# A change to a kernel

A Trainium2 kernel in raw Bass. Each change is traced through the code before it is run; then its result is given, and at the end why.

## The inputs

The reference program's inputs, by name, type and shape:

~~~text
L0_attn_x: float32 [4, 1024, 128]
L0_attn_qkv_w: float32 [384, 128]
L0_attn_temperature: float32 [16, 1, 1]
L0_attn_proj_w: float32 [128, 128]
L0_attn_proj_b: float32 [128]
L0_ffn_weight_q: int8 [128, 128]
L0_ffn_weight_scale: float32 [128]
L0_ffn_bias: float32 [128]
L1_attn_Wq: float32 [128, 128]
L1_attn_Wk: float32 [128, 128]
L1_attn_Wv: float32 [128, 128]
L1_attn_q_gamma: float32 [8]
L1_attn_q_beta: float32 [8]
L1_attn_k_gamma: float32 [8]
L1_attn_k_beta: float32 [8]
L1_attn_Wo: float32 [128, 128]
L1_attn_bo: float32 [128]
L1_ffn_w_gate: int32 [384, 128]
L1_ffn_w_up: int32 [384, 128]
L1_ffn_w_down: int32 [128, 384]
~~~

## The kernel

This version passes the check below. Parts that the changes do not touch are left out, as marked.

~~~python
from contextlib import ExitStack
import numpy as np
import concourse.bass as bass
from concourse import mybir
ALU = mybir.AluOpType
ACT = mybir.ActivationFunctionType
AX = mybir.AxisListType
F32 = mybir.dt.float32
F32R = mybir.dt.float32r
BF16 = mybir.dt.bfloat16
I32 = mybir.dt.int32
I8 = mybir.dt.int8
P = 128
B, S, C = 4, 1024, 128
H, D = 16, 8
GH = 4
GB = H // GH
HR = P // GH
SR = HR // 2
HALF = 512
NH2 = S // HALF
KT = S // P
TC = HALF // P
# ... lines 24 to 26 left out
PARTS = 2
PRODUCTS = PARTS * PARTS
SLOTS = 3
PS = 8
KB = 4
VB = 4
BK = HALF // 32
ACC, SIDE = 6, 7
# ... lines 35 to 38 left out
BOUND = 60.0
# ... lines 40 to 44 left out
NP = len(PASSES)
# ... lines 46 to 69 left out
STEPS = []
# ... lines 71 to 73 left out
NS = len(STEPS)
HOLDS = [[s for s in range(NS) if p_ in [x[0] for x in STEPS[s][1]]] for p_ in range(NP)]
FIRST, LAST_STEP = [x[0] for x in HOLDS], [x[-1] for x in HOLDS]
STEPS = [(*x, FIRST[x[0]] == s, LAST_STEP[x[0]] == s) for s, x in enumerate(STEPS)]
# ... lines 78 to 103 left out
FIRST_KEYS = [("prep", 1, "pe", "qkT", 1), ("prep", 1, "dve", "scale_q", 0), ("prep", 1, "pe", "qkT", 0)]
def lanes():
# ... lines 106 to 109 left out
        if PASSES[p][3] == GB - 1 and p < NP - 1:
            turns += [(None, p, "dve", "yT", p), (None, p, "pe", "proj", p)]
    return {"p": FIRST_KEYS + [u for c in range(2, NCH) for u in unit("prep", c)],
            "m": [u for c in range(NCH) for u in unit("mid", c)] + unit("last", NCH - 2),
# ... lines 114 to 120 stand in the diff
tm - m p m < <m < <mmmpm < mp <m mp <m mp m tm <t t <mm
<mp <m <mmp mm - <pmm pp |mm <mm mm |m |pm tm - <m - m <p mm <mm
m p <m p < <mmpm p m |t <tm t | <mm mtp | <mp <mm < mt m
tt <m <llm mlmm <mm <mmm |l |ml m pm ppm m <mm <l t <lm <lmm <lm p |lm
lm l < mm < l <m l <l <pl <llt <p t <tll <mmp mm mp <l <mp mm
p m m |t <mm <mmp mm m < pmp mp pm mp <m <m <mmp ttm m tm <m
# ... lines 127 to 143 left out
    assert all(next(x, None) is None for x in left.values())
# ... lines 145 to 148 left out
    for name, c, e, what, k in [x for items in SIDE_ORDER for x in items]:
# ... lines 150 to 153 left out
FILL = number_fills()
def slot_of(name, c, what, k):
    for s, items in enumerate(SIDE_ORDER):
        for x in items:
            if (x[0], x[1], x[3], x[4]) == (name, c, what, k):
                return s
    assert (name, c) in (("prep", 0), ("prep", 1), ("last", NCH - 1)), (name, c, what, k)
    return -1 if name == "prep" else NS + 1
def check_order():
    for p, (layer, b, qh, g) in enumerate(PASSES):
        job = ("prep", "mid")[layer]
# ... lines 165 to 172 left out
class Chain:
    def __init__(self, eng, sem):
        self.eng, self.sem, self.n = eng, sem, 0
    def step(self, ins):
        self.n += 1
        ins.then_inc(self.sem, 1)
        return self.n
    def need(self):
        self.eng.wait_ge(self.sem, self.n)
    def link(self, ins):
        self.step(ins)
        self.need()
def bc(ap, shape):
    return ap.to_broadcast(shape)
def rsqrt_first(v, ch, y, x, t):
    ch.link(v.tensor_scalar(y.bitcast(I32), x.bitcast(I32), -0.5, float(RSQRT_SEED), ALU.mult, ALU.add))
    ch.link(v.scalar_tensor_tensor(out=t, in0=y, scalar=-RSQRT_STEP, in1=y, op0=ALU.mult, op1=ALU.mult))
    ch.link(v.tensor_tensor(t, t, x, ALU.mult))
    ch.link(v.scalar_tensor_tensor(out=y, in0=t, scalar=RSQRT_STEP * 2.38924456, in1=y, op0=ALU.add, op1=ALU.mult))
def rsqrt_second(v, ch, y, x, t):
    root = 0.375 ** 0.5
    ch.link(v.scalar_tensor_tensor(out=t, in0=y, scalar=root, in1=y, op0=ALU.mult, op1=ALU.mult))
    ch.link(v.tensor_tensor(t, t, x, ALU.mult))
    ch.link(v.scalar_tensor_tensor(out=t, in0=t, scalar=-1.25 / root, in1=t, op0=ALU.add, op1=ALU.mult))
    ch.link(v.scalar_tensor_tensor(out=y, in0=t, scalar=1.875, in1=y, op0=ALU.add, op1=ALU.mult))
def program(nc, a, ctx):
    sb = lambda n, s, d: ctx.enter_context(nc.sbuf_tensor(n, s, d))
    sem = lambda n: ctx.enter_context(nc.semaphore(n))
    parts_dram = nc.dram_tensor("parts_scratch", (2, 2, B, GB * P, S), F32, kind="Internal").ap()
# ... lines 202 to 210 stand in the diff
    w_hid = sb("w_hid", [P, 2, HID], F32R)
    w_down = sb("w_down", [P, HID], F32)
    vecs = sb("vecs", [P, 4, C], F32)
    small = sb("small", [P, H + 4 * D], F32)
    temp = small[:, 0:H]
    gb = small[:, H:H + 4 * D].rearrange("p (n u d) -> p n u d", n=2, u=2)
    rope = sb("rope", [P, KT, 2, D], F32)
    rot = sb("rot", [P, 3, KT, 2, D], F32)
    ident = sb("ident", [P, P], F32)
    ident_b = sb("ident_b", [P, P], BF16)
    q_st = sb("q_st", [P, KB, HALF], F32R)
    k_st = sb("k_st", [P, KB, S], F32R)
# ... lines 223 to 228 left out
    far = sb("far", [P, 2], I32)
# ... lines 230 to 236 left out
    xT = sb("xT", [P, 2, HALF], F32)
    th_end = [xT[:, n, :] for n in range(2)]
    warm = sb("warm", [P, HALF], BF16)
    job = {}
    for name in ("prep", "mid"):
        job[name] = {
            "qkv": sb(f"{name}_qkv", [P, TC, 3 * C], F32),
            "qk": sb(f"{name}_qk", [P, TC, 2 * C], F32), "st": sb(f"{name}_st", [P, 3, TC * 32], F32),
            "part": sb(f"{name}_part", [P, 2, PARTS, HALF], F32R),
        }
    tok = {}
    for name in ("mid", "last"):
        y12 = sb(f"{name}_y12", [P, 2, TC, C], F32)
        tok[name] = {
            "st": sb(f"{name}_tok", [P, 7, 2 * TC], F32), "bn": sb(f"{name}_bn", [P, TC, 6], F32),
# ... lines 252 to 257 stand in the diff
    yTp = sb("yTp", [P, PARTS, HALF], F32R)
    cst = sb("cst", [P, 3, 2 * H], F32)
    yo = sb("yo", [P, TC, C], F32)
    xq = sb("xq", [P, TC, C], BF16)
    xqT = sb("xqT", [P, HALF], BF16)
    hT = sb("hT", [P, NJ, HALF], F32)
    w_hid_i = hT[:].bitcast(I32).rearrange("p j s -> p (j s)")[:, 0:3 * HID].rearrange("p (n c) -> p n c", n=3)
    th = sb("th", [P, 2, HALF], F32)
# ... lines 266 to 278 stand in the diff
    v_in, more_v_in = sem("v_in"), sem("more_v_in")
    scores_ready = sem("scores_ready")
    probs_ready = sem("probs_ready")
    masked = sem("masked")
    sums_ready = sem("sums_ready")
    sums_turned = sem("sums_turned")
# ... lines 285 to 291 stand in the diff
    end_shift, end_norm_act, out_act = sem("end_shift"), sem("end_norm_act"), sem("out_act")
    named = lambda what: {n: sem(f"{n}_{what}") for n in job}
    qkv_copied = sem("qkv_copied")
    v_stored = named("v_stored")
    qk_ready = named("qk_ready")
    parts_ready = sem("parts_ready")
    parts_out = {n: [sem(f"{n}_{x}_out") for x in ("q", "k")] for n in job}
    second_k_out = sem("second_k_out")
    own = {n: sem(f"{n}_own") for n in ("prep", "mid", "last", "turn")}
    xq_ready = sem("xq_ready")
    bias_added = sem("bias_added")
    attn_ready, norm_ready = sem("attn_ready"), {n: sem(f"{n}_norm") for n in tok}
    tanh_ready, out_ready, y_out = sem("tanh_ready"), sem("out_ready"), sem("y_out")
    row_scores, row_read, shift_made = sem("row_scores"), sem("row_read"), sem("shift_made")
# ... lines 306 to 312 stand in the diff
    PAIR = 2 * P
    pair = lambda h: slice(h * PAIR, (h + 1) * PAIR)
    tiles = lambda h: slice(2 * h, 2 * h + 2)
    TURN_BANK, DOWN_BANK = (4, 5), (ACC, SIDE, 0, 1)
    HOLD = (5, 18, 2, 2, 6)
    th_of = lambda j: th[:, 0, :] if j == 0 else th_end[j - 1]
    tiles_of = lambda c: slice((c % NH2) * TC, (c % NH2 + 1) * TC)
    def chunks_needed(layer, b, qh):
        return b * NH2 + (NH2 if layer == 0 else qh + 1)
    def first_rows(eng, p, u, dst, y):
        part = job["prep"]["part"][p * HR:(p + 1) * HR, u, y % PARTS if u else y // PARTS, :]
        eng.dma_start(dst[y:P:PRODUCTS, p, 0:HALF].bitcast(F32), part.bitcast(F32)).then_inc(rows_in[p], 16)
    def parts_sent(eng, name, u, n):
        pools = (name, u) == ("prep", 1) and n > 1
        eng.wait_ge(parts_out[name][u], 16 * PARTS * (n - pools))
        if pools:
            eng.wait_ge(second_k_out, 16 * PARTS)
    def wait_copied(eng, name, c):
        if (name, c) in (("prep", 0), ("prep", 1)):
            eng.wait_ge(qkv_copied, c + 1)
        else:
            eng.wait_ge(side_read, FILL[name, c, "qkv", TC - 1] + 1)
    def send_parts(eng, name, c, u):
        if (name, c) == ("prep", 0):
            eng.wait_ge(parts_ready, 2 - u)
        else:
            eng.wait_ge(side_read, FILL[name, c, "qkT", u] + 1)
        view = parts_dram[layer_job.index(name), u, c // NH2].rearrange("(r y) s -> r y s", y=PRODUCTS)
        for p in range(PARTS):
            y = slice(p, PRODUCTS, PARTS) if u else slice(p * PARTS, (p + 1) * PARTS)
            eng.dma_start(view[:, y, (c % NH2) * HALF:(c % NH2 + 1) * HALF],
                         bc(buffers(name, c)["part"][:, u, p, :].bitcast(F32).unsqueeze(1), [P, PARTS, HALF])
                         ).then_inc(second_k_out if (name, c, u) == ("prep", 1, 1) else parts_out[name][u], 16)
    block = ctx.enter_context(nc.Block())
    @block.sync
    def _(sp):
        def load_x(c):
            if c >= 2:
                wait_copied(sp, "prep", c - 2)
            sp.dma_start(xT[:, c % 2, :], a["xT"][:, c * HALF:(c + 1) * HALF]).then_inc(x_in[c % 2], 16)
        def rows(p, u, dst, cols, done):
            layer, b, qh, g = PASSES[p]
            sp.dma_start(dst.bitcast(F32), parts_dram[layer, u, b, g * P:(g + 1) * P, cols]).then_inc(done, 16)
        def load_rows(p):
# ... lines 357 to 359 left out
            if p >= KB:
                sp.wait_ge(scores_ready, 2 * (LAST_STEP[p - KB] + 1))
# ... lines 362 to 366 left out
        def store_out(c):
            if c == NCH - 1:
                for h in range(2):
                    sp.wait_ge(*((out_act, 1) if h else (out_ready, c + 1)))
                    sp.dma_start(a["out"][c * HALF + h * PAIR:c * HALF + (h + 1) * PAIR, :].rearrange("(t p) c -> p t c", p=P),
                                 yo[:, tiles(h), :]).then_inc(y_out, 16)
                return
# ... lines 374 to 379 stand in the diff
                         (w_ffn8[:], a["w0_ffn"]), (w_hid_i[:, 0, :], a["w_gate"]),
                         (w_hid_i[:, 1, :], a["w_up"]),
                         (w_hid_i[:, 2, :].rearrange("p (j c) -> p j c", j=NJ),
                          a["w_down"].rearrange("(j p) c -> p j c", p=P)),
                         (vecs[:].rearrange("p n c -> p (n c)"), a["vecs"].partition_broadcast(P)),
                         (rope[:].rearrange("p t a d -> p t (a d)"), a["rope"].rearrange("(t p) a -> p t a", p=P))):
            sp.dma_start(dst, src).then_inc(late_in, 16)
# ... lines 387 to 395 stand in the diff
        far_scores = sp.value_load(far_any[0:1, 0:1], min_val=0, max_val=1)
        sp.wait_ge(side_read, FILL["prep", 1, "qkT", 1] + 1)
        for y in range(PRODUCTS):
            sp.dma_start(k_st[y:P:PRODUCTS, 0, HALF:S].bitcast(F32),
                         job["mid"]["part"][0:P // PRODUCTS, 1, y % PARTS, :].bitcast(F32)).then_inc(more_rows_in, 16)
# ... lines 401 to 405 left out
        def shift_rows(p):
            sp.wait_ge(shift_copied, p + 1)
            sp.dma_start(shift_dram.rearrange("r (t q) -> (r t) q", q=P), shiftT[:]).then_inc(shift_out, 16)
            sp.wait_ge(shift_out, p * 16 + 16)
            for h in range(GH):
                sp.dma_start(shift_st[h * HR:h * HR + PARTS, p % 2, :].bitcast(F32),
                             shift_dram[h * PARTS:(h + 1) * PARTS, :]).then_inc(shift_in, 16)
        todo = [(first_slot(p), 0, "shifts", p, None) for p in range(NP)]
# ... lines 414 to 426 left out
        todo.sort(key=lambda x: x[:2])
# ... lines 428 to 452 left out
    def _(pool):
# ... lines 454 to 475 left out
        def add_bias(p):
            layer, b, qh, g = PASSES[p]
            c = b * NH2 + qh
            if p == GB - 1:
                pool.wait_ge(late_in, 16 * NLATE)
                pool.wait_ge(x_first_in, 16)
            elif p == 2 * GB - 1:
                pool.wait_ge(x_rest_in, 16 * (NCH - 1))
            if layer:
                pool.wait_ge(side_filled, FILL["mid", c, "normT", 0] + 1)
            g_.tensor_tensor(x_all[:, c, :, :], x_all[:, c, :, :], bc(vecs[:, 3 * layer, :].unsqueeze(1), [P, TC, C]),
                             ALU.add).then_inc(bias_added, 1)
        def mask(s):
# ... lines 489 to 496 left out
        pool.wait_ge(qkv_copied, 1)
        pool.sem_inc(v_stored["prep"], 1)
        pool.wait_ge(pool_consts, 4)
        copy_v(0, slice(0, TC)).then_inc(v_in, 1)
        store_v("prep", 1)
        pool.wait_ge(v_stored["prep"], 2)
        copy_v(0, slice(TC, KT)).then_inc(more_v_in, 1)
        g_.memset(v_st[:, 1:VB], 0.0).then_inc(pool_consts, 1)
        g_.memset(future[:], 0.0).then_inc(pool_consts, 1)
        pool.wait_ge(pool_consts, 6)
        g_.memset(v_st[:, 1:VB:2, :, :, SR + D:SR + D + 1], 1.0).then_inc(pool_consts, 1)
        g_.memset(v_st[:, 2, :, :, D:D + 1], 1.0).then_inc(pool_consts, 1)
# ... lines 509 to 519 stand in the diff
            todo.append((max([LAST_STEP[p - VB] + 3 if p >= VB else 0] + [s + 1 for s in got]), 2, "load", p))
        for name in job:
            for c in range(2 if name == "prep" else 0, NCH):
                todo.append((slot_of(name, c, "qkv", TC - 1) + 1, 1, name, c))
        todo += [(FIRST[p - 1], 3, "bias", p) for p in range(GB - 1, NP, GB)]
        todo.sort(key=lambda x: x[:2])
        for _, _, what, n in todo:
            if what == "bias":
# ... lines 528 to 533 stand in the diff
                store_v(what, n)
    @block.scalar
    def _(act):
        def tanh(c, j):
# ... lines 538 to 569 stand in the diff
            for pr in range(2):
                k = 2 * s + pr
                act.wait_ge(scores_ready, k + 1)
                nc.scalar.activation(probs[:, k % PS, :, 0:w], slot(k)[:, :, 0:w], ACT.Exp).then_inc(probs_ready, 1)
# ... lines 574 to 584 left out
        for t in range(2, TC):
            scaled(t, tok["last"]["y1"][:, t, :], ps[:, t, 0:P]).then_inc(end_norm_act, 1)
        for h in range(2):
            act.wait_ge(end_turned, h + 1)
            nc.scalar.activation(yTp[:, 0, pair(h)], ps[:, TURN_BANK[h], 0:PAIR], ACT.Copy).then_inc(end_high, 1)
        for j in range(NJ):
            act.wait_ge(end_filled, 2 * j + 1)
            nc.scalar.activation(th_of(j), ps[:, 2 * j, :], ACT.Tanh, scale=0.5 / 127).then_inc(tanh_ready, 1)
# ... lines 593 to 598 left out
    def _(pe):
        mm, tp = nc.tensor.matmul, nc.tensor.transpose
        def turn4(src, dst, idn):
            for t in range(TC):
                last_ = tp(dst[:, t * P:(t + 1) * P], src(t), idn[:])
            return last_
# ... lines 605 to 607 left out
        def quarters(dst, src, w, first=True, last=True):
            for n in range(P // HR):
                row = slice(n * HR, (n + 1) * HR)
                last_ = mm(dst[row, :], src[:, row], w, start=first, stop=last)
            return last_
        def down(k):
            for j in range(NJ):
                last_ = quarters(side[:, k * P:(k + 1) * P], hT[:, j, k * P:(k + 1) * P], w_down[:, j * P:(j + 1) * P],
                                 j == 0, j == NJ - 1)
            return last_
        def end():
# ... lines 619 to 629 left out
            for t in range(TC):
                pe.wait_ge(*((end_norm, t + 1) if t < 2 else (end_norm_act, t - 1)))
                last_ = tp(ps[:, TURN_BANK[t // 2], t % 2 * P:(t % 2 + 1) * P], tok["last"]["y1"][:, t, :], ident[:])
                if t % 2:
                    last_.then_inc(end_turned, 1)
            hold(HOLD[2], 0)
            part = lambda u, j, n: mm(ps[:, 2 * j + u, :], w_hid[:, u, j * P:(j + 1) * P], yTp[:, n, :],
# ... lines 637 to 641 left out
            for u in range(2):
                part(u, 0, 1).then_inc(end_filled, 1)
            for j in range(1, NJ):
                for u in range(2):
                    part(u, j, 0)
                    part(u, j, 1).then_inc(end_filled, 1)
# ... lines 648 to 650 left out
            for j in range(NJ):
                pe.wait_ge(h_ready, j + 1)
                for t in range(TC):
                    if j == 0 and t >= 2:
                        residual(t)
                    last_ = mm(ps[:, DOWN_BANK[t], 0:P], hT[:, j, t * P:(t + 1) * P],
                               w_down[:, j * P:(j + 1) * P], start=False, stop=(j == NJ - 1))
                    if j == NJ - 1:
                        last_.then_inc(end_down, 1)
                for _ in range(HOLD[3 + j] if j < NJ - 1 else 0):
# ... lines 661 to 668 stand in the diff
                    pe.wait_ge(late_consts, 1)
                pe.wait_ge(attn_ready, k // GB + 1)
                for t in range(TC):
                    last_ = quarters(side[:, t * P:(t + 1) * P], attn[:, t * P:(t + 1) * P], w_out[:, layer, :])
            elif what == "normT":
                pe.wait_ge(norm_ready[lane(name, c)], norm_number(name, c))
                last_ = turn4(lambda t: x_all[:, c, t, :] if name == "mid" else tok[lane(name, c)]["y1"][:, t, :], side, ident)
            elif what == "xqT":
                pe.wait_ge(xq_ready, c + 1)
                last_ = turn4(lambda t: xq[:, t, :], side_b, ident_b)
            elif what == "ffn":
                for t in range(TC):
                    last_ = mm(side[:, t * P:(t + 1) * P], xqT[:, t * P:(t + 1) * P], w_ffn[:], start=True, stop=True)
            elif what == "qkv":
                src = xT[:, c % 2] if name == "prep" else yT
                if name == "prep" and k == 0:
                    pe.wait_ge(x_in[c % 2], c // 2 * 16 + 16)
                last_ = quarters(side[:, 0:3 * C], src[:, k * P:(k + 1) * P], w_qkv[0 if name == "prep" else 1])
            elif what == "qkT":
                pe.wait_ge(qk_ready[name], 2 * c + 2 - k)
                last_ = turn4(lambda t: buffers(name, c)["qk"][:, t, k * C:(k + 1) * C], side, ident)
            elif what in ("gate", "up"):
                for n in range(PARTS):
                    last_ = mm(side, w_hid[:, 0 if what == "gate" else 1, k * P:(k + 1) * P], yTp[:, n, :],
                               start=(n == 0), stop=(n == PARTS - 1))
            elif what == "down":
                last_ = down(k)
            last_.then_inc(side_filled, 1)
        def scores(k, shifted):
# ... lines 698 to 704 stand in the diff
                pe.wait_ge(more_rows_in, 16 * PRODUCTS)
            if k % 2 == 0 and tiles_[0][0:2] == (1, TC):
                pe.wait_ge(second_rows_in, 16)
            if k >= SLOTS:
                pe.wait_ge(probs_ready, k - SLOTS + 1)
            for p, kt, lo, at, n in tiles_:
                for e in range(2):
                    h = k % 2 * 2 + e
                    row = slice(h * HR, (h + 1) * HR)
                    last_ = mm(slot(k)[:, e, at:at + n], k_st[row, p % KB, kt * P:(kt + 1) * P],
                               q_st[row, p % KB, lo:HALF], start=True, stop=not shifted)
                    if shifted:
                        row = slice(h * HR, h * HR + PARTS)
                        last_ = mm(slot(k)[:, e, at:at + n], ones_st[row, :], shift_st[row, p % 2, lo:HALF], start=False, stop=True)
            last_.then_inc(scores_ready, 1)
        def sums(s):
# ... lines 721 to 732 left out
            for x, (p, kt, lo, at, n) in enumerate(tiles_):
                for h in range(GH):
                    last_ = mm(acc[HR * h:HR * (h + 1), lo:HALF], v_st[:, p % VB, kt, h, :],
                               probs[:, (2 * s + h // 2) % PS, h % 2, at:at + n], start=FIRST[p] == s and p % 2 == 0 and x == 0,
                               stop=LAST_STEP[p] == s and p % 2 == 1 and x == len(tiles_) - 1, skip_group_check=True)
            last_.then_inc(sums_ready, 1)
        def shifts(p):
# ... lines 740 to 743 left out
            if p == 0:
                pe.wait_ge(more_rows_in, 16 * PRODUCTS)
# ... lines 746 to 749 left out
            for r in range(NR):
# ... lines 751 to 755 left out
                for kh in range(-(-keys // HALF)):
                    w = min(HALF, keys - kh * HALF)
                    last_ = mm(ps[:, 2 * (r % 2) + kh, 0:w], q_st[row, p % KB, t * P:(t + 1) * P],
                               k_st[row, p % KB, kh * HALF:kh * HALF + w], start=True, stop=True)
                last_.then_inc(row_scores, 1)
            pe.wait_ge(shift_made, p + 1)
            tp(ps[:, 4, 0:P], shift_parts[:].bitcast(F32).rearrange("p z h a t -> p (z h a t)"), ident[:]).then_inc(shiftT_ps, 1)
            pe.wait_ge(shift_in, 64 * (p + 1))
        def keep_warm(n, bank):
# ... lines 765 to 811 stand in the diff
            end()
        with pe.If(far_scores < 1):
            steps(False)
# ... lines 815 to 817 left out
    def _(dve):
        v = nc.vector
        tt, ts, stt = v.tensor_tensor, v.tensor_scalar, v.scalar_tensor_tensor
        chain = {n: Chain(dve, own[n]) for n in own}
        cc = Chain(dve, sem("consts_own"))
        shift_chain = Chain(dve, shift_own)
        def first_consts():
# ... lines 825 to 843 stand in the diff
            ch.link(ts(far[:, 1:2], m[:, 1:2], BOUND, None, ALU.is_gt))
            ch.link(tt(far_any[:], far[:, 0:1], far[:, 1:2], ALU.max))
            dve.sem_inc(flags_made, 1)
        def later_consts(what, k):
            ch = cc
            full, half = [P, KT, 2, D], [P, KT, 2, D // 2]
            by_pos = lambda n, j: gb[:, n, :, j].unsqueeze(1)
# ... lines 851 to 856 left out
            elif what == "centre":
                heads = w_qkv[1][:, 0:2 * C].rearrange("p (h d) -> p h d", d=D)
                mean = cst[:, 2, :]
# ... lines 860 to 876 left out
        def layernorm(name, what, src, dst, done=None):
            ch, s_, bn = chain[name], tok[name]["st"], tok[name]["bn"]
# ... lines 879 to 882 left out
            elif what == "ln_aggr":
# ... lines 884 to 886 left out
                mv = s_[:, 0, :].rearrange("p (t a) -> p t a", a=2)
# ... lines 888 to 898 left out
        def rows_norm(name, c, what):
            j, ch = buffers(name, c), chain[name]
            qk, sq, out, s_ = j["qkv"][:, :, 0:2 * C], j["sq"], j["qk"], j["st"]
            if (name, c) == ("prep", 0):
                qk = ps[:, 0:TC, 0:2 * C]
            n = TC * (2 if name == "prep" else 2 * H)
            if name == "prep":
                by = lambda x: x.rearrange("p t (u c) -> p t u c", c=C)
                per = lambda k: s_[:, k, 0:n].rearrange("p (t u) -> p t u", u=2)
                wide = [P, TC, 2, C]
            else:
                by = lambda x: x.rearrange("p t (h d) -> p t h d", d=D)
                per = lambda k: s_[:, k, 0:n].rearrange("p (t h) -> p t h", t=TC)
                wide = [P, TC, 2 * H, D]
# ... lines 913 to 1035 left out
        def read(name, c, what, k):
            fill = FILL[name, c, what, k]
# ... lines 1038 to 1045 left out
            elif what == "normT" and name == "last":
                ch = chain[lane(name, c)]
                ch.link(v.tensor_copy(yTp[:, 0, :], side))
                tt(yTp[:, 1, :], side, yTp[:, 0, :].bitcast(F32), ALU.subtract).then_inc(side_read, 1)
            elif what == "normT":
                v.tensor_copy(yT[:], side).then_inc(side_read, 1)
            elif what == "xqT":
                v.tensor_copy(xqT[:], side_b).then_inc(side_read, 1)
            elif what == "ffn":
                ch, y2, xs = chain[name], tok[name]["y2"], tok[name]["st"][:, 5, 0:TC]
                for t in range(TC):
                    op = stt(out=y2[:, t, :], in0=side_t[:, t, :], scalar=xs[:, t:t + 1], in1=vecs[:, 1, :],
                             op0=ALU.mult, op1=ALU.mult)
                    op.then_inc(side_read, 1) if t == TC - 1 else ch.step(op)
                ch.need()
                got()
            elif what == "qkv":
# ... lines 1063 to 1066 left out
                v.tensor_copy(job[name]["qkv"][:, k, :], side[:, 0:3 * C]).then_inc(side_read, 1)
                if k == TC - 1:
                    got()
            elif what == "qkT":
                part, ch = buffers(name, c)["part"], chain[name]
                if k == 1 and c and (name, c) != ("prep", 1):
                    for u in range(2):
                        parts_sent(dve, name, u, c)
                if k == 1 and (name, c) == ("mid", 0):
                    for u in range(2):
# ... lines 1077 to 1083 stand in the diff
                    stt(out=part[:, 0, 1, :], in0=side, scalar=tcol, in1=part[:, 0, 0, :].bitcast(F32), op0=ALU.mult,
                        op1=ALU.subtract).then_inc(side_read, 1)
                else:
                    ch.link(v.tensor_copy(part[:, k, 0, :], side))
                    tt(part[:, k, 1, :], side, part[:, k, 0, :].bitcast(F32), ALU.subtract).then_inc(side_read, 1)
            elif what == "gate":
                v.tensor_copy(gate_sb[:, k % 2, :], side).then_inc(side_read, 1)
            elif what == "up":
                dve.wait_ge(tanh_ready, c * NJ + (k + 1))
                chain[lane(name, c)].link(stt(out=th[:, k % 2, :], in0=th[:, k % 2, :], scalar=1.0, in1=gate_sb[:, k % 2, :], op0=ALU.add, op1=ALU.mult))
                stt(out=hT[:, k, :], in0=side, scalar=0.5 / 127 ** 3, in1=th[:, k % 2, :], op0=ALU.mult,
                    op1=ALU.mult).then_inc(side_read, 1)
            elif what == "down":
                b = tok[lane(name, c)]
                tt(b["y2"][:, k, :], side_t[:, k, :], b["y1"][:, k, :], ALU.add).then_inc(side_read, 1)
                if k == TC - 1:
                    got()
        def shifts(p):
# ... lines 1102 to 1117 left out
            tt(shift_parts[:, 0, :, 1, :], m, shift_parts[:, 0, :, 0, :].bitcast(F32),
               ALU.subtract).then_inc(shift_made, 1)
            dve.wait_ge(shiftT_ps, p + 1)
            ch.link(v.tensor_copy(shiftT[:], ps[0:GH * PARTS * TC, 4, 0:P]))
            dve.sem_inc(shift_copied, 1)
# ... lines 1123 to 1147 stand in the diff
            for s in range(NS + 1):
                if shifted:
                    for p in range(NP):
                        if first_slot(p) == s:
                            shifts(p)
                units([x for x in SIDE_ORDER[s] if x not in FIRST_KEYS])
# ... lines 1154 to 1158 left out
        for n, ch in chain.items():
# ... lines 1160 to 1163 left out
def rope_table():
    pos = np.arange(S, dtype=np.float32)[:, None]
    di = np.arange(0, D, 2, dtype=np.float32) / np.float32(D)
    theta = pos * np.exp(-di * np.float32(np.log(10000.0)), dtype=np.float32)
    cos = np.repeat(np.cos(theta), 2, axis=1)
# ... lines 1169 to 1174 stand in the diff
    import concourse.bacc as bacc
    from concourse.bass_utils import run_bass_kernel_spmd as run
    g = {k: np.asarray(v) for k, v in inputs.items()}
# ... lines 1178 to 1184 stand in the diff
        "w_gate": g["L1_ffn_w_gate"].T, "w_up": g["L1_ffn_w_up"].T, "w_down": g["L1_ffn_w_down"].T,
        "vecs": np.concatenate([g["L0_attn_proj_b"], g["L0_ffn_weight_scale"], g["L0_ffn_bias"], g["L1_attn_bo"]]),
        "small": np.concatenate([g["L0_attn_temperature"].reshape(H), g["L1_attn_q_gamma"], g["L1_attn_k_gamma"],
                                 g["L1_attn_q_beta"], g["L1_attn_k_beta"]]),
        "rope": rope_table(),
    }
    arrays = {k: np.ascontiguousarray(v) for k, v in arrays.items()}
# ... lines 1192 to 1199 left out
~~~

## The check

Each version is built for the chip and then run in the instruction-level simulator with its race detector on. The run must end, and the outputs must be finite and agree with the reference within bounds. A version can fail by a data race, a semaphore race, a deadlock, NaN or inf, wrong values, a read of memory that it has not written, or a refusal by the build. The simulator fills memory that was never written with NaN and refuses most reads of bytes that still belong to an earlier tile.

## Change 1, to the kernel above

~~~diff
--- before.py
+++ after.py
@@ -114,7 +114,7 @@
             "l": [u for c in range(NCH - 2) for u in unit("last", c)],
             "c": unit("consts", 0), "t": turns}
 ORDER = """
-p p p - - - - <pc c <cp < p - <pp - pp |tc < <p pp
+- - - - - p p p <pcc <cp < p - <pp - pp |tc < <p pp
 < <p < <p - <p - <p < pp <p <p |ttp |p |tm mmmm < <pmm m p
 - <m < |mmm <mm m | |mmm tm - m - <m - <m mm <mpmm < <mm pm
 < <mp < <m t <tm t <mm <mpmm <m mm |p mmp mm <m |mm - |m |mpm p
@@ -202,9 +202,10 @@
     shift_dram = nc.dram_tensor("shift_scratch", (GH * PARTS, HALF), F32, kind="Internal").ap()
     x_all = sb("x_all", [P, NCH, TC, C], F32)
     v_all = sb("v_all", [P, 2, 2, KT, C], F32)
-    w_cols = sb("w_cols", [P, 6 * C + 4], F32)
-    w_qkv = [w_cols[:, 0:3 * C], w_cols[:, 3 * C + 4:6 * C + 4]]
-    tcol = w_cols[:, 3 * C:3 * C + 1]
+    w_cols = sb("w_cols", [P, 6 * C + 8], F32)
+    w_qkv = [w_cols[:, 0:3 * C], w_cols[:, 3 * C + 8:6 * C + 8]]
+    tcol, first_tcol = w_cols[:, 3 * C:3 * C + 1], w_cols[:, 3 * C + 1:3 * C + 2]
+    low_q, sign_q, low_k, sign_k = [w_cols[:, 3 * C + n:3 * C + n + 1] for n in range(2, 6)]
     w_out = sb("w_out", [P, 2, C], F32)
     w_ffn8 = sb("w_ffn8", [P, C // 4], I32)
     w_ffn = sb("w_ffn", [P, C], BF16)
@@ -252,6 +253,9 @@
             "y1": y12[:, 0], "y2": y12[:, 1], "both": y12,
         }
     job["prep"]["sq"] = job["prep"]["qk"]
+    first_qk = job["prep"]["qkv"][:].rearrange("p t c -> p (t c)")[:, 0:TC * 2 * HR * PRODUCTS].rearrange(
+        "p (t u f y) -> p t u f y", t=TC, u=2, y=PRODUCTS)
+    first_sign = job["mid"]["part"][:, 0, :, :]
     job["mid"]["sq"] = tok["mid"]["both"][:].rearrange("p a t c -> p (a t c)").rearrange("p (t c) -> p t c", t=TC)
     yT = sb("yT", [P, HALF], F32)
     squares = attn[:, 0:C]
@@ -266,13 +270,13 @@
     gate_sb = sb("gate_sb", [P, 2, HALF], F32)
     ps = ctx.enter_context(nc.psum_tensor("ps", [P, 8, HALF], F32))
     acc, side = ps[:, ACC, :], ps[:, SIDE, :]
-    head_bank = {1: ps[:, TC, :], 0: ps[:, TC + 1, :]}
+    FIRST_BANK, V_BANK = (5, 4), 5
     side_b = side.bitcast(BF16)[:, 0:HALF]
     def slot(k):
         q = k % SLOTS
         return ps[:, 2 * q:2 * q + 2, :]
     w_in, small_in, late_in = sem("w_in"), sem("small_in"), sem("late_in")
-    x_first_in, x_rest_in, head_copied = sem("x_first_in"), sem("x_rest_in"), sem("head_copied")
+    x_first_in, x_rest_in = sem("x_first_in"), sem("x_rest_in")
     pool_consts, flags_made, late_consts = sem("pool_consts"), sem("flags_made"), sem("late_consts")
     rows_in = [sem(f"rows_in{n}") for n in range(KB)]
     more_rows_in, second_rows_in = sem("more_rows_in"), sem("second_rows_in")
@@ -285,7 +289,8 @@
     side_filled, side_read = sem("side_filled"), sem("side_read")
     x_in = [sem(f"x_in{n}") for n in range(2)]
     warm_ready, head_qkv, norms_ready = sem("warm_ready"), sem("head_qkv"), sem("norms_ready")
-    tcol_made, head_high = sem("tcol_made"), sem("head_high")
+    tcol_made, first_scaled, first_turned = sem("tcol_made"), sem("first_scaled"), sem("first_turned")
+    first_signed, first_made = sem("first_signed"), sem("first_made")
     head_turned, end_filled, h_ready, end_down = sem("head_turned"), sem("end_filled"), sem("h_ready"), sem("end_down")
     end_attn, end_proj, end_norm, end_turned = sem("end_attn"), sem("end_proj"), sem("end_norm"), sem("end_turned")
     end_high, end_low = sem("end_high"), sem("end_low")
@@ -306,7 +311,8 @@
     shiftT_ps, shift_copied, shift_own = sem("shiftT_ps"), sem("shift_copied"), sem("shift_own")
     shift_out, shift_in = sem("shift_out"), sem("shift_in")
     POOL_CONSTS = 11
-    WARM = (10, 4, 0, 22, 7)
+    HEAD_SQUARES = 2
+    WARM = (8, 7)
     NLATE = 9
     layer_job = ("prep", "mid")
     buffers = lambda name, c: job["mid" if (name, c) == ("prep", 1) else name]
@@ -374,6 +380,8 @@
             sp.wait_ge(out_ready, c + 1)
             sp.dma_start(a["out"][c * HALF:(c + 1) * HALF, :].rearrange("(t p) c -> p t c", p=P), yo[:]).then_inc(y_out, 16)
         load_x(0)
+        sp.wait_ge(w_in, 16)
+        sp.wait_ge(x_in[0], 16)
         load_x(1)
         for dst, src in ((w_qkv[1], a["w1_qkv"]),
                          (w_out[:, 0, :], a["w0_proj"]), (w_out[:, 1, :], a["w1_out"]),
@@ -387,9 +395,6 @@
         load_x(2)
         for u, dst in ((1, k_st), (0, q_st)):
             sp.wait_ge(parts_ready, 2 - u)
-            for y in range(PRODUCTS // 2):
-                first_rows(sp, 0, u, dst, y)
-        for u, dst in ((1, k_st), (0, q_st)):
             for y in range(PRODUCTS):
                 first_rows(sp, 1, u, dst, y)
         sp.wait_ge(flags_made, 1)
@@ -509,11 +514,10 @@
         g_.affine_select(out=future[:], in_=future[:], compare_op=ALU.is_ge, fill=-1e38, base=0,
                          pattern=[[-1, P]], channel_multiplier=1).then_inc(pool_consts, 1)
         g_.tensor_copy(ident_b[:], ident[:]).then_inc(pool_consts, 1)
-        send_parts(pool, "prep", 1, 1)
         pool.wait_ge(pool_consts, 10)
         g_.memset(shift_parts[:].bitcast(F32), 0.0).then_inc(pool_consts, 1)
         g_.memset(ones_st[:].bitcast(F32), 1.0).then_inc(pool_consts, 1)
-        todo = [(s + 1, 0, "mask", s) for s in range(NS) if STEPS[s][3]]
+        todo = [(slot_of("prep", 1, "qkT", 1) + 1, 0, "send", 1)] + [(s + 1, 0, "mask", s) for s in range(NS) if STEPS[s][3]]
         for p in range(1, NP):
             layer, b, qh, g = PASSES[p]
             got = [slot_of(layer_job[layer], c, "qkv", TC - 1) for c in range(chunks_needed(layer, b, qh))]
@@ -528,6 +532,8 @@
                 add_bias(n)
             elif what == "mask":
                 mask(n)
+            elif what == "send":
+                send_parts(pool, "prep", n, 1)
             elif what == "load":
                 load_v(n)
             else:
@@ -538,32 +544,30 @@
             act.wait_ge(side_read, FILL["last", c, "gate", j] + 1)
             nc.scalar.activation(th[:, j % 2, :], gate_sb[:, j % 2, :], ACT.Tanh, scale=0.5 / 127).then_inc(tanh_ready, 1)
         def head():
-            act.dma_start(w_cols[:, 0:3 * C + 1], a["w0_qkv"]).then_inc(w_in, 16)
+            act.dma_start(w_cols[:, 0:3 * C + 6], a["w0_qkv"]).then_inc(w_in, 16)
             act.dma_start(small[:], a["small"].partition_broadcast(P)).then_inc(small_in, 16)
-            def square(c, t):
-                for u in range(2):
-                    done = 2 * (c * TC + t) + u
-                    if done:
-                        act.wait_ge(norms_ready, done)
-                    nc.scalar.activation(squares, ps[:, c * TC + t, u * C:(u + 1) * C], ACT.Square,
-                                         accum_out=buffers("prep", c)["st"][:, 0, 2 * t + u:2 * t + u + 1]).then_inc(norms_ready, 1)
+            def square(n, src, sums_):
+                if n:
+                    act.wait_ge(norms_ready, n)
+                nc.scalar.activation(squares, src, ACT.Square, accum_out=sums_).then_inc(norms_ready, 1)
+            act.wait_ge(head_qkv, 1)
             for t in range(TC):
-                act.wait_ge(head_qkv, t + 1)
-                square(0, t)
-            nc.scalar.activation(v_all[:, 0, 0, tiles_of(0), :], ps[:, 0:TC, 2 * C:3 * C], ACT.Copy).then_inc(qkv_copied, 1)
+                square(t, ps[:, ACC, t * P:(t + 1) * P], job["prep"]["st"][:, 0, 2 * t:2 * t + 1])
+            act.wait_ge(head_qkv, 3)
+            nc.scalar.activation(v_all[:, 0, 0, tiles_of(0), :], ps[:, V_BANK, :].rearrange("p (t c) -> p t c", t=TC),
+                                 ACT.Copy).then_inc(qkv_copied, 1)
             for t in range(TC):
-                if t == TC - 1:
+                act.wait_ge(head_qkv, 4 + t)
+                for u in range(2 if t < HEAD_SQUARES else 0):
+                    square(TC + 2 * t + u, ps[:, t, u * C:(u + 1) * C], job["mid"]["st"][:, 0, 2 * t + u:2 * t + u + 1])
+                if t == HEAD_SQUARES:
                     act.wait_ge(tcol_made, 1)
-                    act.wait_ge(head_turned, 2)
-                    nc.scalar.activation(job["prep"]["part"][:, 0, 0, :], head_bank[0], ACT.Copy, scale=tcol).then_inc(head_high, 1)
-                act.wait_ge(head_qkv, TC + t + 1)
-                square(1, t)
-                nc.scalar.activation(buffers("prep", 1)["qkv"][:, t, :], ps[:, TC + t, 0:3 * C], ACT.Copy).then_inc(
-                    head_copied if t < TC - 1 else qkv_copied, 1)
-            for u, dst in ((1, k_st), (0, q_st)):
-                act.wait_ge(parts_ready, 2 - u)
-                for y in range(PRODUCTS // 2, PRODUCTS):
-                    first_rows(act, 0, u, dst, y)
+                    for u in (1, 0):
+                        act.wait_ge(first_turned, 2 - u)
+                        nc.scalar.activation(first_sign[:, u, :], ps[:, FIRST_BANK[u], :], ACT.Copy,
+                                             scale=(sign_q, sign_k)[u]).then_inc(first_signed, 1)
+                op = nc.scalar.activation(job["mid"]["qkv"][:, t, :], ps[:, t, 0:3 * C], ACT.Copy)
+            op.then_inc(qkv_copied, 1)
         head()
         for s in range(NS):
             p, tiles_, w, m, first, last = STEPS[s]
@@ -661,8 +665,7 @@
                     mm(ps[:, SIDE, 0:P], warm[:, 0:P], warm[:, 0:P], start=False, stop=False)
         def stage(name, c, what, k):
             fill = FILL[name, c, what, k]
-            if fill:
-                pe.wait_ge(side_read, fill)
+            pe.wait_ge(*((side_read, fill) if fill else (parts_ready, 2)))
             if what == "proj":
                 layer, b, qh, g = PASSES[k]
                 if k == GB - 1:
@@ -698,7 +701,7 @@
             s, tiles_ = k // 2, STEPS[k // 2][1]
             for p in dict.fromkeys(x[0] for x in tiles_):
                 if k % 2 == 0 and FIRST[p] == s:
-                    pe.wait_ge(rows_in[p % KB], 32 * (p // KB + 1) + (32 * PRODUCTS - 32 if p % KB < 2 else 0))
+                    pe.wait_ge(*((first_made, 2) if not p else (rows_in[p % KB], 32 * (p // KB + 1) + {0: -32, 1: 32 * PRODUCTS - 32}.get(p % KB, 0))))
                     if shifted:
                         shifts(p)
             if k % 2 == 0 and tiles_[0][0:2] == (0, TC):
@@ -765,47 +768,57 @@
             for _ in range(n):
                 mm(ps[:, bank, :], warm[:, 0:P], warm[:], start=True, stop=True)
         pe.wait_ge(warm_ready, 1)
-        keep_warm(WARM[0], SIDE)
+        keep_warm(WARM[0], 0)
         pe.wait_ge(w_in, 16)
-        for c in range(2):
-            pe.wait_ge(x_in[c], 16)
+        pe.wait_ge(x_in[0], 16)
+        for n, bank in enumerate((ACC, SIDE, V_BANK)):
             for t in range(TC):
-                mm(ps[:, c * TC + t, 0:3 * C], xT[:, c, t * P:(t + 1) * P], w_qkv[0],
-                   start=True, stop=True).then_inc(head_qkv, 1)
+                last_ = mm(ps[:, bank, t * P:(t + 1) * P], xT[:, 0, t * P:(t + 1) * P], w_qkv[0][:, n * C:(n + 1) * C],
+                           start=True, stop=True)
+            last_.then_inc(head_qkv, 1)
+        pe.wait_ge(x_in[1], 16)
+        for t in range(TC):
+            mm(ps[:, t, 0:3 * C], xT[:, 1, t * P:(t + 1) * P], w_qkv[0], start=True, stop=True).then_inc(head_qkv, 1)
         pe.wait_ge(pool_consts, 2)
+        pe.wait_ge(qkv_copied, 1)
         for u in (1, 0):
-            pe.wait_ge(head_copied, 2 - u)
-            keep_warm(WARM[2 - u], TC + 1 - u)
-            pe.wait_ge(qk_ready["prep"], 2 - u)
-            turn4(lambda t: job["prep"]["qk"][:, t, u * C:(u + 1) * C], head_bank[u], ident).then_inc(head_turned, 1)
-        pe.wait_ge(qkv_copied, 1)
-        keep_warm(WARM[3], 0)
-        pe.wait_ge(qkv_copied, 2)
+            pe.wait_ge(first_scaled, 2 - u)
+            for t in range(TC):
+                last_ = tp(ps[:, FIRST_BANK[u], t * P:(t + 1) * P], first_qk[:, t, u, :, :].rearrange("p f y -> p (f y)"), ident[:])
+            last_.then_inc(first_turned, 1)
         pe.wait_ge(flags_made, 1)
         far_scores = pe.value_load(far_any[0:1, 0:1], min_val=0, max_val=1)
+        pe.wait_ge(qkv_copied, 2)
+        def head_turn(u):
+            pe.wait_ge(qk_ready["prep"], 2 - u)
+            if not u:
+                pe.wait_ge(parts_ready, 1)
+            turn4(lambda t: job["prep"]["qk"][:, t, u * C:(u + 1) * C], side, ident).then_inc(head_turned, 1)
         def steps(shifted):
             if shifted:
+                head_turn(1)
+                head_turn(0)
                 for name, c, e, what, k in FIRST_KEYS:
                     if e == "pe":
                         stage(name, c, what, k)
-            pe.wait_ge(parts_ready, 2)
             for k in range(SLOTS):
                 scores(k, shifted)
             if not shifted:
-                stage("prep", 1, "qkT", 1)
+                head_turn(1)
             for s in range(NS + 1):
                 for k in (2 * s + 3, 2 * s + 4):
                     if k < 2 * NS:
                         scores(k, shifted)
                     if k % 2 and s in BETWEEN:
                         sums(s - 1)
-                    if k < WARM[4]:
+                    if k < WARM[1] and not (s == 0 and not shifted):
                         keep_warm(2, ACC)
+                if s == 0 and not shifted:
+                    head_turn(0)
                 if s and s not in FRONT and s not in BETWEEN:
                     sums(s - 1)
                 for name, c, e, what, k in SIDE_ORDER[s]:
-                    if e == "pe" and (name, c, e, what, k) != FIRST_KEYS[0] and \
-                            not (shifted and (name, c, e, what, k) in FIRST_KEYS):
+                    if e == "pe" and not (shifted and (name, c, e, what, k) in FIRST_KEYS):
                         stage(name, c, what, k)
                 if s in FRONT:
                     sums(s - 1)
@@ -825,19 +838,24 @@
             v.memset(warm[:], 0.0).then_inc(warm_ready, 1)
             ch = cc
             dve.wait_ge(w_in, 16)
-            ch.link(v.reciprocal(tcol, tcol))
-            ch.link(ts(tcol, tcol, 1.0 / D, None, ALU.mult))
+            both = w_cols[:, 3 * C:3 * C + 2]
+            ch.link(v.reciprocal(both, both))
+            ch.link(ts(both, both, 1.0 / D, None, ALU.mult))
+            of_q = w_cols[:, 3 * C + 2:3 * C + 4]
+            ch.link(ts(of_q, of_q, first_tcol, None, ALU.mult))
             dve.sem_inc(tcol_made, 1)
             dve.wait_ge(small_in, 16)
             ch.link(v.reciprocal(temp, temp))
             ch.link(ts(gb[:, :, 0, :], gb[:, :, 0, :], float(D) ** -0.5, None, ALU.mult))
-        def flags():
+        def flags(part):
             ch = cc
             m = cst[:, 0, :]
-            ch.link(v.tensor_reduce(m[:, 0:1], temp, AX.X, ALU.max,
-                                    apply_absolute_value=True))
-            ch.link(ts(far[:, 0:1], m[:, 0:1], BOUND * D, None, ALU.is_gt))
-            ch.link(v.tensor_reduce(m[:, 2:4], gb[:, 0, :, :], AX.X, ALU.max, apply_absolute_value=True))
+            if not part:
+                ch.step(v.tensor_reduce(m[:, 0:1], temp, AX.X, ALU.max, apply_absolute_value=True))
+                ch.step(v.tensor_reduce(m[:, 2:4], gb[:, 0, :, :], AX.X, ALU.max, apply_absolute_value=True))
+                return
+            ch.need()
+            ch.step(ts(far[:, 0:1], m[:, 0:1], BOUND * D, None, ALU.is_gt))
             ch.link(v.tensor_reduce(m[:, 4:6], gb[:, 1, :, :], AX.X, ALU.add, apply_absolute_value=True))
             ch.link(stt(out=m[:, 2:4], in0=m[:, 2:4], scalar=float(D) ** 0.5, in1=m[:, 4:6], op0=ALU.mult, op1=ALU.add))
             ch.link(stt(out=m[:, 1:2], in0=m[:, 2:3], scalar=2.0 * MARGIN, in1=m[:, 3:4], op0=ALU.mult, op1=ALU.mult))
@@ -1077,7 +1095,6 @@
                         parts_sent(dve, "prep", u, 2)
                     dve.wait_ge(more_rows_in, 16 * PRODUCTS)
                 if k == 1 and (name, c) == ("prep", 2):
-                    dve.wait_ge(rows_in[0], 32 * PRODUCTS)
                     dve.wait_ge(rows_in[1], 32 * PRODUCTS)
                 if name == "prep" and k == 0:
                     ch.link(ts(part[:, 0, 0, :], side, tcol, None, ALU.mult))
@@ -1123,25 +1140,55 @@
         def units(items):
             for name, c, e, what, k in items:
                 read(name, c, what, k) if e == "pe" else piece(name, c, what, k)
+        def head():
+            ch, part, qk = chain["prep"], job["prep"]["part"], job["prep"]["qk"]
+            per = lambda c, k: buffers("prep", c)["st"][:, k, 0:2 * TC].rearrange("p (t u) -> p t u", u=2)
+            by_t = lambda x: x.rearrange("p (t c) -> p t c", t=TC)
+            roots = lambda c: [rows_norm("prep", c, what) for what in ("rs1", "rs2")]
+            dve.wait_ge(head_qkv, 2)
+            bn, mv, mean2 = tok["last"]["bn"], tok["last"]["st"][:, 0, :], tok["last"]["st"][:, 1, 0:TC]
+            mean, var = mv[:, 0:2 * TC:2], mv[:, 1:2 * TC:2]
+            for t in range(TC):
+                ch.step(v.bn_stats(bn[:, t, :], by_t(side)[:, t, :]))
+            ch.need()
+            for t in range(TC):
+                ch.step(v.bn_aggr(mv[:, 2 * t:2 * t + 2], bn[:, t, :]))
+            ch.need()
+            ch.link(stt(out=mean2, in0=mean, scalar=float(C), in1=mean, op0=ALU.mult, op1=ALU.mult))
+            ch.link(stt(out=per(0, 0)[:, :, 1], in0=var, scalar=float(C), in1=mean2, op0=ALU.mult, op1=ALU.add))
+            dve.wait_ge(norms_ready, TC)
+            roots(0)
+            for u in (1, 0):
+                op = tt(first_qk[:, :, u, :, :], by_t(ps[:, ACC + u, :])[:, :, 0:HR].unsqueeze(3).to_broadcast([P, TC, HR, PRODUCTS]),
+                        per(0, 1)[:, :, u].unsqueeze(2).unsqueeze(3).to_broadcast([P, TC, HR, PRODUCTS]), ALU.mult)
+                op.then_inc(first_scaled, 1)
+            flags(1)
+            for u, dst in ((1, k_st[:, 0, 0:HALF]), (0, q_st[:, 0, :])):
+                dve.wait_ge(first_signed, 2 - u)
+                stt(out=dst, in0=ps[:, FIRST_BANK[u], :], scalar=(low_q, low_k)[u], in1=first_sign[:, u, :].bitcast(F32),
+                    op0=ALU.mult, op1=ALU.add).then_inc(first_made, 1)
+            for u in (1, 0):
+                tt(qk[:, :, u * C:(u + 1) * C], by_t(ps[:, ACC + u, :]), bc(per(0, 1)[:, :, u].unsqueeze(2), [P, TC, C]),
+                   ALU.mult).then_inc(qk_ready["prep"], 1)
+            dve.wait_ge(head_turned, 1)
+            ch.link(v.tensor_copy(part[:, 1, 0, :], side))
+            tt(part[:, 1, 1, :], side, part[:, 1, 0, :].bitcast(F32), ALU.subtract).then_inc(parts_ready, 1)
+            dve.wait_ge(head_turned, 2)
+            ch.link(ts(part[:, 0, 0, :], side, tcol, None, ALU.mult))
+            stt(out=part[:, 0, 1, :], in0=side, scalar=tcol, in1=part[:, 0, 0, :].bitcast(F32), op0=ALU.mult,
+                op1=ALU.subtract).then_inc(parts_ready, 1)
+            dve.wait_ge(qkv_copied, 2)
+            late = slice(HEAD_SQUARES, TC)
+            wide = lambda x: x.rearrange("p t (u c) -> p t u c", u=2)
+            rest = job["mid"]["sq"][:, late, :]
+            ch.link(tt(rest, job["mid"]["qkv"][:, late, 0:2 * C], job["mid"]["qkv"][:, late, 0:2 * C], ALU.mult))
+            ch.link(v.tensor_reduce(per(1, 0)[:, late, :], wide(rest), AX.X, ALU.add))
+            dve.wait_ge(norms_ready, TC + 2 * HEAD_SQUARES)
+            roots(1)
+            rows_norm("prep", 1, "scale_k")
         first_consts()
-        flags()
-        for c in range(2):
-            dve.wait_ge(norms_ready, 2 * TC * (c + 1))
-            for what in ("rs1", "rs2"):
-                rows_norm("prep", c, what)
-            dve.wait_ge(qkv_copied, c + 1)
-            rows_norm("prep", c, "scale_k")
-            if c == 0:
-                rows_norm("prep", c, "scale_q")
-                part, ch = job["prep"]["part"], chain["prep"]
-                dve.wait_ge(head_turned, 1)
-                ch.link(v.tensor_copy(part[:, 1, 0, :], head_bank[1]))
-                ch.link(tt(part[:, 1, 1, :], head_bank[1], part[:, 1, 0, :].bitcast(F32), ALU.subtract))
-                dve.sem_inc(parts_ready, 1)
-                dve.wait_ge(head_high, 1)
-                ch.link(stt(out=part[:, 0, 1, :], in0=head_bank[0], scalar=tcol, in1=part[:, 0, 0, :].bitcast(F32),
-                            op0=ALU.mult, op1=ALU.subtract))
-                dve.sem_inc(parts_ready, 1)
+        flags(0)
+        head()
         units(FIRST_KEYS)
         far_scores = dve.value_load(far_any[0:1, 0:1], min_val=0, max_val=1)
         def steps(shifted):
@@ -1169,6 +1216,10 @@
     sin = np.repeat(np.sin(theta), 2, axis=1)
     sin[:, :D // 2] *= -1
     return np.ascontiguousarray(np.concatenate([cos, sin], axis=1), dtype=np.float32)
+def low_and_sign():
+    y = np.arange(P) % PRODUCTS
+    low = np.stack([y // PARTS, y % PARTS]).astype(np.float32)
+    return np.stack([low[0], 1 - 2 * low[0], low[1], 1 - 2 * low[1]], axis=1)
 def rows_by_pass(w):
     return w.reshape(GB, GH, D, C).transpose(1, 0, 2, 3).reshape(P, C)
 def kernel(**inputs):
@@ -1178,7 +1229,8 @@
     x = g["L0_attn_x"].reshape(B * S, C)
     arrays = {
         "x": x, "xT": x.T,
-        "w0_qkv": np.concatenate([g["L0_attn_qkv_w"].T, np.repeat(g["L0_attn_temperature"].reshape(H), D)[:, None]], axis=1),
+        "w0_qkv": np.concatenate([g["L0_attn_qkv_w"].T, np.repeat(g["L0_attn_temperature"].reshape(H), D)[:, None],
+                                  np.repeat(g["L0_attn_temperature"].reshape(H)[:GH], HR)[:, None], low_and_sign()], axis=1),
         "w0_proj": rows_by_pass(g["L0_attn_proj_w"].T), "w0_ffn": g["L0_ffn_weight_q"].T,
         "w1_qkv": np.concatenate([g["L1_attn_Wq"].T, g["L1_attn_Wk"].T, g["L1_attn_Wv"].T], axis=1),
         "w1_out": rows_by_pass(g["L1_attn_Wo"].T),
~~~

### Trace

1. Hunks in order.
- ORDER row: `FIRST_KEYS` items (`p p p`) move from slots 0-2 to 5-7; two consts move into slot 8.
- `w_cols` grows by 4 floats; `first_tcol`, `low_*`, `sign_*` become columns 3C+1 to 3C+5; `w_qkv[1]` moves to 3C+8.
- `first_qk` aliases prep `qkv`; `first_sign` aliases `job["mid"]["part"][:, 0]`.
- `head_bank` goes; `FIRST_BANK = (5, 4)` and `V_BANK = 5` come.
- `head_copied` and `head_high` go; `first_scaled`, `first_turned`, `first_signed`, `first_made` come. `WARM` shrinks.
- SP: `load_x(1)` waits for the first loads; `first_rows` only for p=1.
- Pool: the chunk-1 k send moves into `todo`.
- ACT: new `head`.
- PE: fill 0 waits `parts_ready`; pass 0 waits `first_made`; new head, `head_turn`, changed loop.
- DVE: `first_consts`, `flags(part)`, one `rows_in[0]` wait gone, new `head`.
- Host: five more columns.

2. Columns. The host concatenates 384 + 1 + 1 + 4 = 390 = 3C+6, and ACT loads `w_cols[:, 0:3 * C + 6]`. The order low0, 1-2·low0, low1, 1-2·low1 meets `range(2, 6)` as low_q, sign_q, low_k, sign_k. `of_q` is 3C+2:3C+4, the q pair, scaled by `first_tcol` after `both` is inverted and multiplied by 1/D, each linked. `w_qkv[1]` at 392 is disjoint. SBUF growth is 16 bytes.

3. Is the pass-0 layout the one the row DMAs gave? They put feature f, product y on row 4f+y, with q part y//2 and k part y%2. `first_qk[:, t, u, f, y]` flattens to 4f+y with 32·4 = 128 entries, so the transpose lands there. The host's y = row % 4 gives y//2 for low_q and y%2 for low_k. Row r belongs to head r//32, and `np.repeat(temp[:GH], HR)` agrees. With low=0, sign=1 the result is 0·x + rounded(x); with low=1, sign=-1 it is x - rounded(x). For q both columns carry the same factor. Values agree. The alias needs 4·2·128 = 1024 of 1536 floats.

4. Is the k norm right without ACT? `bn_stats`/`bn_aggr` give mean and variance over 128 columns; the two `stt` form 128·mean² and 128·var + 128·mean², the sum of squares. It goes to `st[:, 0, 2t+1]`; ACT writes `st[:, 0, 2t]`. `dve.wait_ge(norms_ready, TC)` precedes `roots(0)`, so all 8 entries exist. The bodies of `rs1`/`rs2` are left out, including the plane for `per(0, 1)`.

5. Head banks. PE writes q into bank 6, k into 7, v into 5, with `head_qkv` 1, 2, 3. ACT squares bank 6 after 1, DVE reads 7 after 2, ACT copies 5 after 3. Chunk 1 fills banks 0-3 with values 4-7, and ACT waits `4 + t` for bank t. DVE first reads bank 6 after `norms_ready` 4, when ACT has left it. The Skill's PSUM page makes two engines on one bank and quadrant a collision, read against read included; no pair overlaps here.

6. Banks 4 and 5. PE waits `qkv_copied` 1, so v has left bank 5. At u=1 it writes bank 4, at u=0 bank 5, behind `first_scaled` 1 and 2. ACT reads bank 4 after `first_turned` 1 and bank 5 after 2. DVE takes bank 4 after `first_signed` 1, bank 5 after 2. `scores(2)` writes banks 4 and 5, but `scores(0)` before it waited `first_made` 2. `scores(0)` and `scores(1)` write banks 0-3 after `qkv_copied` 2, posted by ACT's last copy; the Skill's PSUM page gives ScalarE a strict FIFO queue, so the earlier copies are through.

7. Can `keep_warm` or `head_turn` hit banks 6 and 7 while DVE reads them? `head_turn(1)` waits `qk_ready` 1, posted by the DVE multiply that reads bank 7; the next multiply reads bank 6 only. `head_turn(0)` waits `qk_ready` 2 and `parts_ready` 1, which ends the DVE reads of the first turn. `keep_warm(2, ACC)` is barred at s=0 when not shifted; at s=1 (k=5, 6) PE has passed `qk_ready` 2. When shifted, both turns come first. Stage fill 0 waits `parts_ready` 2, after the second turn's last read. Closed.

8. `squares` scratch: n runs 0-3, then 4, 5 for t=0 and 6, 7 for t=1, each behind `norms_ready` n. DVE waits 4 + 4 = 8. For t=2, 3 DVE squares `mid` `qkv` into `mid` `sq` after `qkv_copied` 2 and reduces into `per(1, 0)[:, late, :]`, shapes [P,2,2,128] to [P,2,2]. All entries of chunk 1 have a writer.

9. Does the late turn of chunk 1 deadlock? DVE stays in `units(FIRST_KEYS)` until PE reaches slot 5, then slot 7. At iteration s PE issues k = 2s+3 and 2s+4. At s=5 k=14 is step 7, and at s=6 k=16 is step 8. The wait for `more_rows_in` stands at the step whose first tile is (0, TC), so that step must be at least 8. The lines that build `STEPS` are left out. The printed waits for (0, TC) and (1, TC), and first-half rows loaded for both passes 0 and 1, fit an order of four tiles of pass 0, four of pass 1, then the second halves: (0, TC) at step 8. At slot 5 the k turn precedes s=6, so the order holds exactly on that reading. It is the thinnest margin.

10. The other waits. PE k=3 waits `probs_ready` 1; ACT leaves `head` after `first_turned` 2, earlier in PE's stream. DVE's wait for `head_turned` 2 is met at s=0. Pass 1 waits `rows_in[1]` ≥ 32 + 96 = 128: eight SP DMAs of 16, issued after `parts_ready`. Pass 4 waits 64 - 32 = 32 on `rows_in[0]`, right now that pass 0 posts nothing there. Pool's send has key 6; bias and masks belong later, and loads before it need only chunks 0 and 1.

11. Buffer reuse. The removed `rows_in[0]` wait protected part rows 0-31 from DMAs that no longer exist; rows 32-63 keep `rows_in[1]`. `first_sign` is overwritten by chunk 1's `qkT` 0 on DVE, after the DVE reads themselves and ACT's `first_signed`. `first_qk` is read by PE until `first_turned` 2; DVE is past `first_signed` 2 before any prep-2 write. `load_x(2)` waits `qkv_copied` 1, after all chunk-0 matmuls. `k_st[:, 0, 0:HALF]` is disjoint from the later HALF:S DMAs.

12. Legality and flags. Every two-tensor DVE op has at most one PSUM input; the [P,4,32,4] broadcasts have three free dims, like the existing `wide`. ACT `Copy` with a column scale into F32R was already the form used with `tcol`. In `flags(1)`, `ch.need()` covers both reductions, and the unlinked `far` write is covered by the next `link`. `tcol_made` covers `sign_q`, and through DVE's `w_in` wait also `sign_k`.

13. Weighing. No printed line gives a failure. The riskiest new access is `scores(0)` reading DVE-written `q_st`/`k_st`, closed by `pe.wait_ge(first_made, 2)`; the riskiest schedule point is step 9, resting on left-out `STEPS` lines. The forecast is a pass, with a hang as the leading remaining risk.

Verdict before the run: it passes the check (chance of passing: 80 in 100).

### Result

The version passed the check.

## Why change 1 passed

A near version failed with a data race:

~~~text
RaceCondition: Single-core race (core 0)
READ(prep_qkv) without proper synchronization with prior op WRITE(prep_qkv) which is DVE instruction #29, but this READ is only synchronized with DVE instructions through #28.
Prior Instruction I-21739 : DVE TensorTensor out=[dt.float32@prep_qkv_set:[[1536, 128], [256, 4], [1, 128]]] in=[dt.float32@ps_set+3072:[[4096, 128], [128, 4], [1, 32], [0, 4]], dt.float32@prep_st_set+128:[[384, 128], [2, 4], [0, 32], [0, 4]]] op=AluOpType.mult  update:S[first_scaled]++1
[cut]
~~~

From that version to this one:

~~~diff
--- before.py
+++ after.py
@@ -515,9 +515,8 @@
                          pattern=[[-1, P]], channel_multiplier=1).then_inc(pool_consts, 1)
         g_.tensor_copy(ident_b[:], ident[:]).then_inc(pool_consts, 1)
-        send_parts(pool, "prep", 1, 1)
         pool.wait_ge(pool_consts, 10)
         g_.memset(shift_parts[:].bitcast(F32), 0.0).then_inc(pool_consts, 1)
         g_.memset(ones_st[:].bitcast(F32), 1.0).then_inc(pool_consts, 1)
-        todo = [(s + 1, 0, "mask", s) for s in range(NS) if STEPS[s][3]]
+        todo = [(slot_of("prep", 1, "qkT", 1) + 1, 0, "send", 1)] + [(s + 1, 0, "mask", s) for s in range(NS) if STEPS[s][3]]
         for p in range(1, NP):
             layer, b, qh, g = PASSES[p]
@@ -534,4 +533,6 @@
             elif what == "mask":
                 mask(n)
+            elif what == "send":
+                send_parts(pool, "prep", n, 1)
             elif what == "load":
                 load_v(n)
@@ -781,6 +782,6 @@
         pe.wait_ge(pool_consts, 2)
         pe.wait_ge(qkv_copied, 1)
-        pe.wait_ge(first_scaled, 1)
         for u in (1, 0):
+            pe.wait_ge(first_scaled, 2 - u)
             for t in range(TC):
                 last_ = tp(ps[:, FIRST_BANK[u], t * P:(t + 1) * P], first_qk[:, t, u, :, :].rearrange("p f y -> p (f y)"), ident[:])
~~~

The easiest place to break was PE's read of `first_qk`. DVE fills it in two multiplies, u=1 then u=0, each ending in `op.then_inc(first_scaled, 1)`. PE's transposes for u read `first_qk[:, t, u, :, :]`. The rule, from the code and the message: the count waited for must include the write whose bytes are read. `pe.wait_ge(first_scaled, 2 - u)` inside the loop asks 1 before u=1 and 2 before u=0.

The near version waited once, `pe.wait_ge(first_scaled, 1)`, before the loop. Its message names a read of `prep_qkv`, which `first_qk` aliases, synchronized only through DVE #28 while the write is DVE #29, I-21739. That write takes `ps_set+3072`, and 3072/512 = 6, bank `ACC`; its output starts at offset 0 of `prep_qkv`. Both fit u=0. The multiply for u=1, one increment earlier, met the single wait. The message as printed does not name the reader; likely it is the first u=0 transpose on PE.

The remaining chain is `first_turned`, `first_signed`, then `pe.wait_ge` on `(first_made, 2)` for pass 0, so scores follow both DVE writes of `k_st` and `q_st`.

On a chip. No chip run of this version is shown, and a pass in the simulator leaves that open.

The trace in hindsight. Step 6 states the deciding wait, "behind `first_scaled` 1 and 2", but uses it for banks 4 and 5; the data read from `prep_qkv` was not tested by itself, and step 13 instead named the read that `first_made` closes as the riskiest new access and a hang as the leading remaining risk. One false step: step 1, "two consts move into slot 8". Counting tokens, the old row has `<pc` in slot 7 and `c` in slot 8, so one const moves and one was already there. Steps 9 and 10 rested on left-out lines: the order of `STEPS`, and that "bias and masks belong later". The pass settles in the simulator that neither hangs there; step 4's unseen `rs1`/`rs2` bodies also gave accepted values.

To carry over. When one buffer is filled in pieces by several instructions that post one counting semaphore, check that the consumer waits before each piece for the count that includes that piece's write, not once for the first.
